# A change to a kernel

A Trainium2 kernel in Tile. Each change is traced through the code before it is run; then its result is given, and at the end why.

## The reference

~~~python
import numpy as np
import jax
import jax.numpy as jnp
def _softmax(x, axis=-1):
    return jax.nn.softmax(x, axis=axis)
def _gelu(x):
    return jax.nn.gelu(x, approximate=True)
def _silu(x):
    return jax.nn.silu(x)
def _sigmoid(x):
    return jax.nn.sigmoid(x)
def _layernorm(x, axis=-1, eps=1e-05):
    m = jnp.mean(x, axis=axis, keepdims=True)
    v = jnp.var(x, axis=axis, keepdims=True)
    return (x - m) / jnp.sqrt(v + eps)
def _scatter_add(tgt, idx, src, axis=0):
    return tgt.at[idx].add(src)
def _segment_sum(src, seg, n):
    return jax.ops.segment_sum(src, seg, n)
kernel_name = 'mk_adaln_d1_jaxref_r4_b07c2d'
def setup_inputs(seed: int=0):
    np.random.seed(seed)
    _w = jnp.asarray
    def _L0_attn_setup():
        import jax, jax.numpy as jnp
        import numpy as np
        B, P, D = (8, 256, 256)
        H, N = (16, 64)
        key = jax.random.key(seed)
        k1, k2, k3 = jax.random.split(key, 3)
        inputs = jax.random.normal(k1, (B, P, D), dtype=jnp.float32)
        w_qkv = jax.random.normal(k2, (H, 3, D, N), dtype=jnp.float32) * 0.05
        w_o = jax.random.normal(k3, (N * H, D), dtype=jnp.float32) * 0.05
        return {'inputs': inputs, 'w_qkv': w_qkv, 'w_o': w_o}
    _L0_attn_in = _L0_attn_setup()
    def _L0_ffn_setup():
        import jax, jax.numpy as jnp
        import numpy as np
        B, S, HID, DFF, E, K = (4, 512, 256, 1024, 8, 512)
        key = jax.random.key(seed)
        ks = jax.random.split(key, 4)
        sc_h = 1.0 / np.sqrt(HID)
        sc_f = 1.0 / np.sqrt(DFF)
        return {'x': jax.random.normal(ks[0], (B, S, HID), jnp.float32), 'router_w': jax.random.normal(ks[1], (HID, E), jnp.float32) * sc_h, 'router_b': jnp.zeros((E,), jnp.float32), 'w1': jax.random.normal(ks[2], (E, HID, DFF), jnp.float32) * sc_h, 'b1': jnp.zeros((E, DFF), jnp.float32), 'w2': jax.random.normal(ks[3], (E, DFF, HID), jnp.float32) * sc_f, 'b2': jnp.zeros((E, HID), jnp.float32)}
    _L0_ffn_in = _L0_ffn_setup()
    _L0_c = _w((lambda *s: np.random.randn(*s).astype(np.float32) * 0.05)(8, 256))
    _L0_wmod = _w((lambda *s: np.random.randn(*s).astype(np.float32) * 0.05)(256, 6 * 256) * 256 ** (-0.5))
    _d = {'L0_attn_inputs': _L0_attn_in['inputs'], 'L0_attn_w_qkv': _L0_attn_in['w_qkv'], 'L0_attn_w_o': _L0_attn_in['w_o'], 'L0_ffn_router_w': _L0_ffn_in['router_w'], 'L0_ffn_router_b': _L0_ffn_in['router_b'], 'L0_ffn_w1': _L0_ffn_in['w1'], 'L0_ffn_b1': _L0_ffn_in['b1'], 'L0_ffn_w2': _L0_ffn_in['w2'], 'L0_ffn_b2': _L0_ffn_in['b2'], 'L0_c': _L0_c, 'L0_wmod': _L0_wmod}
    _x0 = _d['L0_attn_inputs']
    _d['L0_attn_inputs'] = jax.random.normal(jax.random.fold_in(jax.random.key(seed), 1), (8, 1024, 256), dtype=_x0.dtype)
    del _x0
    return _d
def reference(L0_attn_inputs, L0_attn_w_qkv, L0_attn_w_o, L0_ffn_router_w, L0_ffn_router_b, L0_ffn_w1, L0_ffn_b1, L0_ffn_w2, L0_ffn_b2, L0_c, L0_wmod):
    def _L0_attn_ref(inputs, w_qkv, w_o):
        import jax, jax.numpy as jnp
        import numpy as np
        B, P, D = (8, 256, 256)
        H, N = (16, 64)
        proj = jnp.einsum('bpv,havn->bhapn', inputs, w_qkv)
        q = proj[:, :, 0]
        k = proj[:, :, 1]
        v = proj[:, :, 2]
        head_dim = q.shape[-1]
        scale = 1.0 / jnp.sqrt(jnp.asarray(head_dim, dtype=jnp.float32))
        scores = jnp.einsum('bhqn,bhkn->bhqk', q, k) * scale
        attn = jax.nn.softmax(scores, axis=-1)
        out = jnp.einsum('bhqk,bhkn->bhqn', attn, v)
        b, h, p, n = out.shape
        concat = out.transpose(0, 2, 1, 3).reshape(b, p, h * n)
        return jnp.einsum('bpi,ij->bpj', concat, w_o)
    def _L0_ffn_ref(x, router_w, router_b, w1, b1, w2, b2):
        import jax, jax.numpy as jnp
        import numpy as np
        B, S, HID, DFF, E, K = (4, 512, 256, 1024, 8, 512)
        b, s, h = x.shape
        xf = x.reshape(-1, h)
        logits = xf @ router_w + router_b
        scores = jax.nn.softmax(logits, axis=-1)
        G, idx = jax.lax.top_k(scores.T, K)
        toks = xf[idx]
        h1 = jax.nn.relu(jnp.einsum('ekh,ehf->ekf', toks, w1) + b1[:, None, :])
        eo = jnp.einsum('ekf,efh->ekh', h1, w2) + b2[:, None, :]
        contrib = (eo * G[..., None]).reshape(-1, h)
        y = jnp.zeros_like(xf).at[idx.reshape(-1)].add(contrib)
        return y.reshape(b, s, h)
    x = L0_attn_inputs
    mod = (_silu(L0_c) @ L0_wmod).reshape(L0_c.shape[0], 6, 1, -1)
    sa, ca, ga, sb, cb, gb = (mod[:, 0], mod[:, 1], mod[:, 2], mod[:, 3], mod[:, 4], mod[:, 5])
    ga = (2 * (ga >= 0) - 1) * jnp.maximum(jnp.abs(ga), 0.25)
    gb = (2 * (gb >= 0) - 1) * jnp.maximum(jnp.abs(gb), 0.25)
    h = _layernorm(x, axis=-1) * (1 + ca) + sa
    x = x + ga * _L0_attn_ref(h, L0_attn_w_qkv, L0_attn_w_o)
    h = _layernorm(x, axis=-1) * (1 + cb) + sb
    x = x + gb * _L0_ffn_ref(h, L0_ffn_router_w, L0_ffn_router_b, L0_ffn_w1, L0_ffn_b1, L0_ffn_w2, L0_ffn_b2)
    return x
_drawn_inputs = setup_inputs
def setup_inputs(seed=0):
    import zlib
    import numpy as np
    out = dict(_drawn_inputs(seed))
    spreads = {'L0_ffn_router_b': (0.0, 2.0), 'L0_ffn_b1': (0.0, 2.0), 'L0_ffn_b2': (0.0, 2.0)}
    factors = {'L0_attn_w_qkv': 3.036, 'L0_attn_w_o': 3.014}
    for name, (base, spread) in spreads.items():
        noise = np.random.default_rng([zlib.crc32(name.encode()), seed]).standard_normal(out[name].shape)
        drawn = base * np.exp(spread * noise) if base else spread * noise
        out[name] = jnp.asarray(drawn.astype(out[name].dtype))
    for name, factor in factors.items():
        out[name] = (out[name] * factor).astype(out[name].dtype)
    return out
~~~

## The kernel

This version passes the check below. Parts that the changes do not touch are left out, as marked.

~~~python
from contextlib import ExitStack
import concourse.bass as bass
import concourse.tile as tile
from concourse import mybir
from concourse._compat import with_exitstack
from concourse.masks import make_identity, make_upper_triangular
F32 = mybir.dt.float32
BF16 = mybir.dt.bfloat16
F16 = mybir.dt.float16
I32 = mybir.dt.int32
U16 = mybir.dt.uint16
AF = mybir.ActivationFunctionType
ALU = mybir.AluOpType
AX = mybir.AxisListType
PSUM = bass.MemoryType.PSUM
DRAM = bass.MemoryType.DRAM
P = 128
# ... lines 18 to 34 left out
):
    nc = tc.nc
    B, S, D = x.shape
    H, _, _, N = w_qkv.shape
    E, _, F = w1.shape
# ... lines 40 to 44 left out
    QB = 512
    FC = F // P
    KT = K // P
# ... lines 48 to 50 left out
    const = ctx.enter_context(tc.tile_pool(name="const", bufs=1))
# ... lines 52 to 54 left out
    ones = const.tile([P, P], F32, name="ones")
    nc.gpsimd.memset(ones, 1.0)
# ... lines 57 to 59 left out
    rb = const.tile([P, E], F32, name="rb")
    three = const.tile([P, P], BF16, name="three")
    nc.vector.memset(three, 0.0)
    for j in range(2):
        nc.vector.memset(three[j * N : j * N + 3, :], 1.0)
# ... lines 65 to 83 left out
    def keep_on(dst, n):
        for _ in range(n):
            nc.tensor.matmul(
                dst, three, three.unsqueeze(1).to_broadcast([P, 4, P]), start=True, stop=True
            )
    def rstd_of(pool, mv, n, name, eng=nc.gpsimd):
# ... lines 90 to 92 left out
        nc.gpsimd.tensor_tensor(rs, ve, mhalf[:, :1].to_broadcast([P, n]), ALU.pow)
# ... lines 94 to 101 left out
    NSU = B * NP * 2
    PB = 16
    QH = QB // 2
# ... lines 105 to 107 left out
    work = attn.enter_context(tc.tile_pool(name="work", bufs=2))
    small = attn.enter_context(tc.tile_pool(name="small", bufs=4))
    ps_s = attn.enter_context(tc.tile_pool(name="ps_s", bufs=2, space=PSUM))
    ps_b = attn.enter_context(tc.tile_pool(name="ps_b", bufs=1, space=PSUM))
    ps_av = attn.enter_context(tc.tile_pool(name="ps_av", bufs=1, space=PSUM))
    ps_m = attn.enter_context(tc.tile_pool(name="ps_m", bufs=1, space=PSUM))
# ... lines 114 to 138 left out
    for i in range(NT // 2):
        t = work.tile([P, 2, D], F32, tag="p", name=f"x_first{i}", bufs=PB)
        x_first.append(t)
# ... lines 142 to 152 left out
    def late_loads():
# ... lines 154 to 159 left out
        nc.sync.dma_start(rb, router_b.rearrange("(o e) -> o e", o=1).to_broadcast([P, E]))
# ... lines 161 to 163 left out
    def mod_silu():
        pt = ps_m.tile([P, KC, B], F32, tag="mm", name="pt")
# ... lines 166 to 171 left out
    def mod_columns():
# ... lines 173 to 180 left out
        nc.scalar.activation(modT[:, KC:, :], pm[:, KC:, :], AF.Identity, bias=ones[:, :1])
    def mod_rows(i):
        if i == 0:
            mod_row.append(work.tile([B, 4 * D], F32, tag="rb", name="mrow", bufs=1))
        mrow = mod_row[0]
        pr = bank([B, 2 * D], f"pr{i}")
        for k in range(KC):
            nc.tensor.matmul(
                pr, sT[:, k, :], wm[1 + i][:, k, :], start=(k == 0), stop=(k == KC - 1)
            )
        mod_row.append(pr)
    def mod_copy(i):
        nc.scalar.copy(mod_row[0][:, 2 * i * D : (2 * i + 2) * D], mod_row.pop())
# ... lines 194 to 197 left out
    def gate_side(i, j):
# ... lines 199 to 202 left out
        sizes.append(side)
    def gate_size(i, j):
        g = mod_row[0][:, i * D : (i + 1) * D]
        op, bound = ((ALU.max, 0.25), (ALU.min, -0.25))[j]
        size = small.tile([B, D], F32, tag="at", name=f"size{i}_{j}", bufs=2)
        nc.gpsimd.tensor_scalar(size, g, bound, 1.0, op0=op, op1=ALU.mult)
        nc.gpsimd.tensor_mul(size, size, sizes.pop())
        sizes.append(size)
    def gate_add(i):
        g = mod_row[0][:, i * D : (i + 1) * D]
        nc.gpsimd.tensor_add(g, sizes.pop(0), sizes.pop(0))
    def search_consts(k):
        pool = nc.gpsimd
        if k == 0:
            t = small.tile([P, E, NCT], F32, tag="at", name="whole", bufs=2)
# ... lines 218 to 232 left out
        pool.tensor_copy(
            mine_of[:, : ND * E].rearrange("p (k e) -> p k e", e=E),
            own.unsqueeze(1).to_broadcast([P, ND, E]),
# ... lines 236 to 241 left out
    tops, turned, rows_of, less, probs, sums, avs = {}, {}, {}, {}, {}, {}, {}
    oT_d = [dram.tile([NP, P, S], F32, name=f"oT_d{b}") for b in range(B)]
    steps = {}
    def at(g, where, f, *args):
        steps.setdefault((g, where), []).append((f, args))
    def run(g, where):
        for f, args in steps.pop((g, where), ()):
            f(*args)
    ln_x = {}
    early = [(ps_s, "s")] * 2 + [(ps_m, "mm"), (ps_av, "av")] + [
        (ps_b, "less"), (ps_m, "mm"), (ps_av, "av")
    ] * 3 + [(ps_m, "mm"), (ps_av, "av"), (ps_av, "av")]
    def bank(shape, name):
        pool, tag = early.pop(0) if early else (ps_m, "mm")
        return pool.tile(shape, F32, tag=tag, name=name)
# ... lines 257 to 275 left out
    def ln_out(b, t):
        if t == 0:
            hTs[b] = work.tile([P, KC, S], F32, tag="hT", name=f"hT{b}")
        xt = ln_x.pop((b, t))[0]
# ... lines 280 to 305 left out
    def half_turns(srcs, name):
        pt = ps_s.tile([P, 2, QB], F32, tag="s", name=name)
# ... lines 308 to 356 left out
    def scores_mm(u, c):
        b, p, h = unit(u)
        qt, kt = qks[b, p, 0], qks[b, p, 1]
        ps = ps_s.tile([P, 2, QB], F32, tag="s", name=f"s{u}_{c}")
        n = P if c < NT // 2 else N
        for k in range(0, P, n):
            for j in range(2):
                r = slice(j * N, (j + 1) * N)
                nc.tensor.matmul(
                    ps[k : k + n, j, :], kt[r, c * P + k : c * P + k + n],
                    qt[r, h * QB : (h + 1) * QB], start=True, stop=True,
                )
        return ps
    def scores_out(u, c, ps):
        probs[u, c] = work.tile([P, 2, QB], F32, tag="p", name=f"p{u}_{c}", bufs=PB)
        nc.scalar.copy(probs[u, c], ps)
    def scores_max(u, c, ps):
        if c == 0:
            return
        if c == 1:
            tops[u] = work.tile([P, 2, QB], F32, tag="top", name=f"top{u}", bufs=1)
        nc.vector.tensor_tensor(tops[u], probs[u, 0] if c == 1 else tops[u], ps, ALU.max)
    def max_turn(u):
        top = tops.pop(u)
        turned[u] = ps_b.tile([P, 2, 8, N], F32, tag="less", name=f"tt{u}")
# ... lines 382 to 388 left out
    def split_max(u):
        tt = turned.pop(u)
# ... lines 391 to 397 left out
        whole, rest = (nm[:, i, :].rearrange("p (j t) -> p j t", j=2) for i in range(2))
        nc.vector.tensor_copy(part[0], whole)
        nc.vector.tensor_sub(rest, whole, part[0])
        nc.vector.tensor_copy(part[1], rest)
        nc.vector.tensor_sub(part[2], rest, part[1])
    def max_rows(u):
        pn = ps_m.tile([P, QB], BF16, tag="mm", name=f"pn{u}")
# ... lines 405 to 410 left out
        rows_of[u] = work.tile([P, QB], BF16, tag="nr", name=f"nr{u}")
        nc.scalar.copy(rows_of[u], pn)
    def max_spread(u):
        less[u] = ps_b.tile([P, 2, QB], F32, tag="less", name=f"less{u}")
        rows = rows_of.pop(u)
        for j in range(2):
            r = slice(j * N, (j + 1) * N)
            nc.tensor.matmul(less[u][:, j, :], three[r, :], rows[r, :], start=True, stop=True)
    def subtract(u, c):
        nc.vector.tensor_tensor(probs[u, c], probs[u, c], less[u], ALU.add)
    def exp_of(u, c):
        nc.scalar.activation(probs[u, c], probs[u, c], AF.Exp)
    def values_mm(u, c):
        b, p, h = unit(u)
        if c == 0:
            avs[u] = ps_av.tile([P, QB], F32, tag="av", name=f"av{u}")
# ... lines 427 to 433 left out
    def values_out(u):
# ... lines 435 to 440 left out
        nc.scalar.copy(oTs[b, p][:, h * QB : (h + 1) * QB], avs.pop(u))
    def add_up(u, i):
        pts = [probs.pop((u, 2 * i + k)) for k in range(2)]
        if i == 0:
            sums[u] = work.tile([P, 2, QB], F32, tag="acc", name=f"acc{u}")
# ... lines 446 to 451 left out
    def den_out(u):
        pd = ps_m.tile([P, QH], F32, tag="mm", name=f"pd{u}")
        den_mm(pd, sums.pop(u))
        den_store(u, pd)
    def den_mm(pd, src, start=True, stop=True):
        for j in range(2):
            for i in range(2):
                r = (2 * j + i) * 32
                nc.tensor.matmul(
                    pd[r : r + 32, :], ones[:, :32], src[:, j, i * QH : (i + 1) * QH],
                    start=start, stop=stop, tile_position=(0, r),
                )
    def den_store(u, pd):
# ... lines 465 to 467 left out
        if (b, p) == (B - 1, NP - 2):
            dst = den_d[b, p, h] = dram.tile([2, QB], F32, name=f"den_d{b}_{p}_{h}")
        else:
            if h == 0:
                den_d[b, p] = dram.tile([2, S], F32, name=f"den_d{b}_{p}")
            dst = den_d[b, p][:, h * QB : (h + 1) * QB]
        nc.sync.dma_start(dst.rearrange("j (i q) -> j i q", i=2), den[::32, :])
    dens = {}
    def den_load(b, p):
        dens[b, p] = small.tile([P, 2 * S // P], F32, tag="dq", name=f"dq{b}_{p}", bufs=2)
        nc.sync.dma_start(
            dens[b, p], den_d.pop((b, p)).rearrange("j s -> (j s)").rearrange("(p c) -> p c", p=P)
        )
    def den_inv(b, p):
        nc.vector.reciprocal(dens[b, p], dens[b, p])
        rd = dram.tile([2, S], F32, name=f"rden_d{b}_{p}")
        nc.sync.dma_start(
            rd.rearrange("j s -> (j s)").rearrange("(p c) -> p c", p=P), dens.pop((b, p))
        )
        rden_d[b, p] = rd
    def den_spread(b, p):
        dens[b, p] = work.tile([P, S], F32, tag="rb", name=f"rb{b}_{p}", bufs=1)
        rd = rden_d.pop((b, p))
        for j in range(2):
            nc.sync.dma_start(
                dens[b, p][j * N : (j + 1) * N, :], rd[j : j + 1, :].to_broadcast([N, S])
            )
    def den_mul(b, p):
        oT = oTs.pop((b, p))
        nc.gpsimd.tensor_tensor(oT, oT, dens.pop((b, p)), ALU.mult)
# ... lines 498 to 502 left out
    raw = {}
    def half_load(h):
        d = tail["dq", h] = small.tile([P, 2 * QB // P], F32, tag="dq", name=f"dq_half{h}", bufs=2)
# ... lines 506 to 508 left out
    def half_inv(h):
        nc.vector.reciprocal(tail["dq", h], tail["dq", h])
        rd = tail["rd", h] = dram.tile([2, QB], F32, name=f"rden_half{h}")
# ... lines 512 to 514 left out
    def half_spread(h):
        t = tail["rb", h] = work.tile([P, QB], F32, tag="rb", name=f"rb_half{h}", bufs=1)
        for j in range(2):
            nc.sync.dma_start(
                t[j * N : (j + 1) * N, :], tail["rd", h][j : j + 1, :].to_broadcast([N, QB])
            )
    def half_mul(h):
        at_hand[B - 1, NP - 2] = oTs[B - 1, NP - 2]
        half = oTs[B - 1, NP - 2][:, h * QB : (h + 1) * QB]
        nc.gpsimd.tensor_tensor(half, half, tail["rb", h], ALU.mult)
    def tail_set():
# ... lines 526 to 529 left out
        nc.sync.dma_start(tail["gate"], mod_d[B - 1 : B, :D].to_broadcast([P, D]))
# ... lines 531 to 537 left out
    def tail_gates():
        w = wo[:, 4:, :]
        nc.vector.tensor_tensor(
            w, w, tail["gate"].unsqueeze(1).to_broadcast([P, NP - 4, D]), ALU.mult
# ... lines 542 to 559 left out
    def part_out(t):
        if "part" not in tail:
            tail["part"] = work.tile([P, 4, D], F32, tag="ot", name="part")
        po = ps_m.tile([P, D], F32, tag="mm", name=f"part{t}")
# ... lines 564 to 570 left out
    def fill(t, p0, p1):
        if not pos:
            for i in range(2):
                po = ps_s.tile([P, 2, QB], F32, tag="s", name=f"po_last{i}")
# ... lines 575 to 577 left out
    def late_den(u, cs=(), acc=True, start=True):
        if start:
            tail["pd"] = ps_m.tile([P, QH], F32, tag="mm", name=f"pd{u}")
        for c in cs:
            den_mm(tail["pd"], probs.pop((u, c)), start=(start and c == cs[0]), stop=False)
        if acc:
            den_mm(tail["pd"], sums.pop(u), start=False)
# ... lines 585 to 587 left out
    def late_spread(u):
        rb = tail["rb"] = ps_m.tile([P, QB], F32, tag="mm", name=f"rb{u}")
        for i in range(2):
            nc.tensor.matmul(
                rb[:, i * QH : (i + 1) * QH], tail["pick"][:, i, :], tail["den"],
                start=True, stop=True,
            )
    def late_mul(u):
        b, p, h = unit(u)
        at_hand[b, p] = oTs[b, p]
        half = oTs[b, p][:, h * QB : (h + 1) * QB]
        nc.vector.tensor_mul(half, half, tail["rb"])
# ... lines 600 to 622 left out
    def add_norm(t):
        row, rs, mv = o_h[B - 1, t]
        if t in by_pool:
            h2, (plus, times) = row[:, :D], (mods[B - 1][:, m, :] for m in range(2))
# ... lines 627 to 630 left out
            nc.gpsimd.tensor_add(h2, h2, plus)
# ... lines 632 to 638 left out
    def out_load(b, t):
        if t == 0:
            mods[b] = work.tile([P, 3, D], F32, tag="mod", name=f"mod{b}", bufs=1)
            nc.sync.dma_start(
                mods[b].rearrange("p m d -> p (m d)"),
                mod_d[b : b + 1, :].to_broadcast([P, 3 * D]),
# ... lines 645 to 651 left out
    def out_proj(pool, b, t):
        n = f"{b}_{t}"
        po = pool.tile([P, D], F32, tag="mm", name=f"po{n}")
        ot = o_t.pop((b, t))
# ... lines 656 to 662 left out
    def out_add(b, t):
        n = f"{b}_{t}"
        po = o_t.pop((b, t))
        x1 = o_x[b, t]
        tmp = small.tile([P, D], F32, tag="at", name=f"at{n}", bufs=2)
# ... lines 668 to 675 left out
    def out_norm(b, t):
# ... lines 677 to 679 left out
        x1 = o_x.pop((b, t))[:, 0, :]
# ... lines 681 to 687 left out
    def out_turn(pool, b, t, tag="mm"):
# ... lines 689 to 704 left out
    def out_route(pool, b, t, tag="mm"):
        pl = pool.tile([P, 2, E], F32, tag=tag, name=f"pl{b}_{t}")
        route_rows(pl, o_x.pop((b, t)), range(2))
# ... lines 708 to 716 left out
    def logits(b, t, pl):
        n = f"{b}_{t}"
        lg = small.tile([P, 2, E], F32, tag="lg", name=f"lg{n}", bufs=2)
        nc.vector.tensor_add(lg, pl, rb.unsqueeze(1).to_broadcast([P, 2, E]))
# ... lines 721 to 737 left out
        if b == B - 1:
            to_table(b, t, nc.vector)
    def to_table(b, t, eng):
        ex, den = o_x.pop((b, t))
        ct, ci = divmod(b * NT + t, KT)
        eng.tensor_tensor(
            scores[:, ci : ci + 2, :, ct], ex, den.unsqueeze(2).to_broadcast([P, 2, E]), ALU.mult
        )
    def out_store(b, t):
        if b < B - 1:
            to_table(b, t, nc.gpsimd)
        tt = b * NT + t
        for i in range(2):
            row = o_h.pop((b, t + i))
            ct, ci = divmod(tt + i, KT)
            nc.gpsimd.tensor_copy(row[:, D:], scores[:, ci, :, ct])
            nc.sync.dma_start(rows_d[(tt + i) * P : (tt + i + 1) * P, :ROW], row)
            nc.sync.dma_start(h2_d[(tt + i) * P : (tt + i + 1) * P, :], row[:, :D])
    def gates(b):
        nc.sync.dma_start(
            rows_d[b * S : (b + 1) * S, ROW:], gb_d[b : b + 1, :].to_broadcast([S, D])
        )
    def last_mods():
        b = B - 1
        mods[b] = small.tile([P, 2, D], F32, tag="lnx", name=f"mod{b}", bufs=2)
        nc.sync.dma_start(
            mods[b].rearrange("p m d -> p (m d)"), mod_d[b : b + 1, D:].to_broadcast([P, 2 * D])
        )
    def raw_load():
        t = small.tile([P, 2, D], F32, tag="lnx", name="raw", bufs=2)
        t = t.rearrange("p m d -> p (m d)")
        w = 2 * E
# ... lines 770 to 776 stand in the diff
            nc.sync.dma_start(
                raw["mod"][:, m], mod_d[B - 1, (m + 1) * D : (m + 2) * D].rearrange("(k p) -> p k", p=P)
            )
    def raw_weights():
        for m in range(2):
            nc.gpsimd.tensor_tensor(
                raw["rw"][:, :, m], rw, raw["mod"][:, m].unsqueeze(2).to_broadcast([P, KC, E]),
                ALU.mult,
            )
        all_k = raw["rw"].rearrange("p k m e -> p k (m e)")
        nc.gpsimd.tensor_add(raw["sum"], all_k[:, 0], all_k[:, 1])
# ... lines 788 to 799 stand in the diff
    for i in (2, 0):
        at(-1, "m1", qk_task, 0, 0, i)
    at(-1, "m1", ln_out, 0, 2)
    for t in range(3, NT // 2):
        at(0, "m1", ln_out, 0, t)
    at(0, "m1", v_task, 0, 0, 0)
    for i in (1, 3):
        at(i // 2, "m1", qk_task, 0, 0, i)
    for t in (1, 2):
        at(t + 1, "m1", v_task, 0, 0, t)
    for b in range(B):
        for p in range(NP):
            P0 = 8 * (b * NP + p)
            for i, g in enumerate((-7, -6, -5, -2)):
                if P0:
                    at(P0 + g, "m1", qk_task, b, p, i)
            if p % 2 == 0:
                for t, g in enumerate((-9, -3, -1, 5)):
                    if P0 or g > 0:
                        at(P0 + g, "m1", v_task, b, p // 2, t)
            if b == B - 1 and p >= NP - 2:
                continue
            d = 2
            at(P0 + 17 + d, "load", den_load, b, p)
            at(P0 + 18 + d, "post", den_inv, b, p)
            at(P0 + 19 + d, "load", den_spread, b, p)
            at(P0 + 20 + d, "pool", den_mul, b, p)
        if b + 1 < B:
            for t in range(NT):
                g = 64 * (b + 1) + 18 + 8 * t
                late = 0
                if b + 1 == B - 1:
# ... lines 832 to 835 left out
                at(g, "m2", out_proj, ps_m, b, t)
                at(g + 1, "add", out_add, b, t)
                at(g + 1, "sum", out_sum, b, t)
                at(g + 2, "post", out_stats, b, t)
                at(g + 3, "pool", out_norm, b, t)
                if t % 2:
                    g += 6 - late
                    at(g, "turn", out_turn, None, b, t - 1)
                    at(g + 1, "head", out_route, ps_m, b, t - 1)
                    at(g + 2, "post", out_exp, b, t - 1)
                    at(g + 4, "post", out_score, b, t - 1)
                    at(g + 5, "pool", out_store, b, t - 1)
    for u in range(NSU - 2):
        at(4 * u + (13 if u < NSU - 3 else 11), "m2", den_out, u)
    for b in range(B):
        at(64 * b + 30, "load", gates, b)
    for i in range(2):
        at(4 + i, "m1", mod_rows, i)
        at(4 + i, "m2", mod_copy, i)
    gate_steps = [(mod_plus,)]
    for i in (0, 3):
        for j in range(2):
            gate_steps += [(gate_side, i, j), (gate_size, i, j)]
        gate_steps.append((gate_add, i))
    for k, f in enumerate(gate_steps):
        at(7 + k, "pool", *f)
    at(7 + len(gate_steps), "load", mod_store)
    for k in range(2):
        at(20 + 2 * k, "pool", search_consts, k)
    G = 4 * NSU
    at(G - 56, "load", tail_set)
    for p in range(4):
        at(G - 51 + 4 * p, "pool", tail_gate, p)
    at(G - 9, "load", tail_load)
# ... lines 870 to 877 stand in the diff
        at(G + g, "load", half_load, h)
        at(G + g + 1, "post", half_inv, h)
        at(G + g + 2, "load", half_spread, h)
        at(G + g + 3, "pool", half_mul, h)
    at(G, "post", tail_gates)
    at(G, "m1", fill, 0, 0, 4)
    at(G + 1, "m1", fill, 0, 4, 6)
    at(G + 1, "m2", late_den, NSU - 2, range(4, NT))
    at(G + 2, "post", late_inv, NSU - 2)
    at(G + 2, "m1", fill, 0, 6, 7)
    at(G + 2, "m1", fill, 1, 0, 4)
    at(G + 3, "m1", late_spread, NSU - 2)
    at(G + 3, "post", late_mul, NSU - 2)
    at(G + 3, "m1", fill, 1, 4, 7)
    for t in range(2):
        at(G + 4, "m1", fill, t, 7, 8)
        at(G + 4, "pool", add_x, t)
    at(G + 4, "pool", part_add)
    at(G + 5, "m1", late_den, NSU - 1, range(4, 6), False)
    at(G + 5, "pool", add_norm, 0)
    engines = mybir.EngineType
    ctx.enter_context(
        tc.manual_schedule(engines={engines.PE, engines.Activation, engines.DVE})
    )
    with tc.manual_schedule():
        first_loads()
        late_loads()
        spin = ps_b.tile([P, 2, QB], F32, tag="less", name="spin")
        spin = spin[:, 0, :].rearrange("p (i m) -> p i m", i=4)
        keep_on(spin, 2)
        mod_silu()
        keep_on(spin, 5)
# ... lines 910 to 916 left out
        keep_on(spin, 2)
# ... lines 918 to 923 left out
        while g < 4 * NSU + LAG or steps:
# ... lines 925 to 936 left out
            if turns:
                max_turn(u - 1)
                split_max(u - 1)
                if exps and not behind:
                    exp_of(*exps.pop(0))
# ... lines 942 to 950 left out
            for _ in range((0, 2, 2, 2)[gm]):
                if subs:
                    subtract(*subs.pop(0))
            run(g, "add")
            run(g, "sum")
            for ucp in fresh:
                scores_max(*ucp)
                if subs:
                    subtract(*subs.pop(0))
            for uc in subs:
                subtract(*uc)
            run(g, "m1")
# ... lines 963 to 995 left out
        def turn_two():
            pt = ps_b.tile([P, 2, 2 * D], F32, tag="less", name="pth_two")
# ... lines 998 to 1001 left out
        def turn_last(i, t, pool, tag):
# ... lines 1003 to 1005 left out
        def route_in(rows):
            if 0 in rows:
                last["pl", 2] = ps_b.tile([P, 4, E], F32, tag="less", name="pl_four")
            for i in rows:
                for k in range(KC):
                    for m in range(2):
                        nc.tensor.matmul(
                            last["pl", 2][m * N : (m + 1) * N, i, :],
                            turned_rows[:, i, k, m * N : (m + 1) * N],
                            raw["rw"][:, k, 1] if i == 3 else rw[:, k, :],
                            start=(k == 0), stop=(k == KC - 1),
                        )
        def keep_warm(n):
            if "spin" not in last:
                last["spin"] = ps_m.tile([P, 4, P], F32, tag="mm", name="spin_last")
            keep_on(last["spin"], n)
        def route(t, pool, tag):
            last["pl", t] = pool.tile([P, 2, E], F32, tag=tag, name=f"pl{b}_{t}")
            route_rows(last["pl", t], o_x.pop((b, t)), range(2))
        softs = {}
        def logits_of(k, t, n):
            w = spare[:, k * 80 : (k + 1) * 80]
            lg = w[:, : n * E].rearrange("p (i e) -> p i e", e=E)
            nm, den = (w[:, m : m + n] for m in (64, 72))
            softs[k] = lg, nm, den
            wide = [P, n, E]
            if n == 2:
                nc.vector.tensor_add(lg, last["pl", t], rb.unsqueeze(1).to_broadcast(wide))
            else:
                nc.vector.tensor_add(
                    lg[:, :3], last["pl", t][:, :3], rb.unsqueeze(1).to_broadcast([P, 3, E])
                )
                nc.vector.scalar_tensor_tensor(
                    lg[:, 3], last["pl", t][:, 3], raw["rs"], raw["plus"], op0=ALU.mult, op1=ALU.add
                )
            nc.vector.tensor_reduce(nm, lg, AX.X, ALU.max)
            nc.vector.tensor_tensor(lg, lg, nm.unsqueeze(2).to_broadcast(wide), ALU.subtract)
        def raw_scale():
            row, rs, mv = o_h[b, NT - 1]
            raw["rs"] = rs
            nc.vector.scalar_tensor_tensor(
# ... lines 1047 to 1053 stand in the diff
            row, rs, mv = o_h[b, NT - 1]
            h2, (plus, times) = row[:, :D], (mods[b][:, m, :] for m in range(2))
            nc.scalar.activation(
                h2, tail["x"][:, NT - 1, :], AF.Identity, scale=rs, bias=raw["less"]
            )
            nc.gpsimd.tensor_mul(h2, h2, times)
            nc.gpsimd.tensor_add(h2, h2, plus)
            o_h[b, NT - 1] = row
        def exp_all(k):
            nc.scalar.activation(softs[k][0], softs[k][0], AF.Exp)
        def scores_of(k, ts):
            lg, nm, den = softs[k]
            nc.vector.tensor_reduce(den, lg, AX.X, ALU.add)
            nc.vector.reciprocal(den, den)
            if len(ts) == 2:
                ct, ci = divmod(b * NT + ts[0], KT)
                nc.vector.tensor_tensor(
                    scores[:, ci : ci + 2, :, ct], lg,
                    den.unsqueeze(2).to_broadcast([P, 2, E]), ALU.mult,
                )
                return
            first = b * NT // KT
            pair = scores[:, 2:4, :, first : first + 2].rearrange("p i e c -> p i c e")
            nc.vector.tensor_tensor(
                pair, lg.rearrange("p (i c) e -> p i c e", i=2),
                den.rearrange("p (i c) -> p i c", i=2).unsqueeze(3).to_broadcast([P, 2, 2, E]),
                ALU.mult,
            )
        u = NSU - 1
        for f, *args in (
            (add_norm, 1), (late_inv, u), (fill, 2, 0, NP), (turn, 0, ps_av, "av"),
            (late_spread, u), (route, 0, ps_b, "less"), (add_x, 2), (late_mul, u),
            (add_norm, 2), (fill, 4, 4, NP), (logits_of, 0, 0, 2), (exp_all, 0),
# ... lines 1087 to 1093 stand in the diff
            (exp_all, 2),
            (scores_of, 2, (2, 6, 3, 7)), (out_store, b, 0), (out_store, b, 2),
            (out_store, b, 4), (out_store, b, 6),
        ):
            f(*args)
    assert not steps, sorted(steps)
    attn.close()
    ew1 = ctx.enter_context(tc.tile_pool(name="ew1", bufs=4))
    fr = ctx.enter_context(tc.tile_pool(name="first_rows", bufs=1))
    ew2 = ctx.enter_context(tc.tile_pool(name="ew2", bufs=4))
    first_rows = [fr.tile([P, D], F32, name=f"first_row{j}") for j in range(KT)]
    ex_w = {}
    def room(e):
        ex_w[e] = (
            ew1.tile([P, KC, F], F32, tag="w1", name=f"w1_{e}"),
            ew2.tile([P, FC, D], F32, tag="w2", name=f"w2_{e}"),
        )
    def load_w1(e):
        nc.sync.dma_start(ex_w[e][0], w1[e].rearrange("(k p) f -> p k f", p=P))
    def load_w2(e, eng=nc.sync):
        eng.dma_start(ex_w[e][1], w2[e].rearrange("(f p) d -> p f d", p=P))
    def load_expert(e):
        room(e)
        load_w1(e)
        load_w2(e)
    for e in range(4):
        room(e)
    for e in range(4):
        load_w2(e, nc.scalar if e in (1, 2) else nc.sync)
    for e in range(4):
        load_w1(e)
    rt = ctx.enter_context(tc.tile_pool(name="route", bufs=1))
# ... lines 1126 to 1142 left out
    nc.sync.dma_start(
        b2_sb.rearrange("p e d -> p (e d)"),
        b2.rearrange("(o e) d -> o (e d)", o=1).to_broadcast([P, E * D]),
    )
    none = rt.tile([P, 1], I32, name="none")
    with tc.tile_pool(name="search", bufs=2) as se, tc.tile_pool(
        name="pos", bufs=1
    ) as po_, tc.tile_pool(name="se_ps", bufs=2, space=PSUM) as sps, tc.tile_pool(
        name="pos_ps", bufs=1, space=PSUM
    ) as pps:
# ... lines 1153 to 1162 left out
        for dst, shape, pattern, mult in (
            (iota_lo, [P, LO], [[1, LO]], 0), (iota_hi, [P, HI], [[1, HI]], 0),
            (part, [P, 1], [[0, 1]], 1), (first, [P, KT, C], [[P, KT], [P * KT, C]], 0),
        ):
            i = counters[dst.name] = po_.tile(shape, I32, name=f"i_{dst.name}")
            nc.gpsimd.iota(i, pattern=pattern, base=0, channel_multiplier=mult)
        nc.gpsimd.memset(none, 0)
        p_sc = [pps.tile([P, KT // 2, P], F32, name=f"p_sc{h}") for h in range(2)]
        for i in range(KT):
            nc.tensor.transpose(
                p_sc[i // 2][:, i % 2, :], scores[:, i].rearrange("p e c -> p (e c)"), ident
            )
        with tc.manual_schedule():
            bits = [t.rearrange("p i t -> p (i t)").bitcast(I32) for t in p_sc]
# ... lines 1177 to 1195 left out
            def firsts():
                nc.scalar.copy(
                    first.rearrange("p (k c) r -> p k c r", k=KT),
                    counters[first.name].unsqueeze(3).to_broadcast([P, KT, C, R]),
# ... lines 1200 to 1206 left out
            def search(key, nb, least, beside):
# ... lines 1208 to 1213 left out
                for s in range(nb // 3):
# ... lines 1215 to 1242 left out
                    for f, *args in beside[s : s + 1]:
                        f(*args)
                    base = se.tile([P, NS + 1], F32, tag="base", name=f"base{n}")
                    nc.vector.tensor_scalar(
                        base, upto if bit else upto_h, float(1 << bit) / (NS + 1), cand[:, :1],
                        op0=ALU.mult, op1=ALU.add,
                    )
                    cnt = se.tile([P, ND, E], BF16, tag="cnt", name=f"cnt{n}")
                    nc.vector.tensor_copy(cnt, pt)
                    nc.tensor.matmul(
                        pc[:, : ND * E], ones_b, cnt.rearrange("p k e -> p (k e)"),
                        start=True, stop=True,
                    )
                    ge = se.tile([P, ND * E + NA], F32, tag="ge", name=f"ge{n}")
                    num = se.tile([P, 1], F32, tag="num", name=f"num{n}")
                    nc.vector.scalar_tensor_tensor(
                        ge, pc, float(K), mine_of, op0=ALU.is_ge, op1=ALU.mult, accum_out=num
                    )
                    cand = se.tile([P, NS + 1], F32, tag="cand", name=f"cand{n}")
                    nc.vector.scalar_tensor_tensor(
                        cand, num.to_broadcast([P, NS + 1]), float(1 << bit), base,
                        op0=ALU.mult, op1=ALU.add,
                    )
                return cand[:, :1]
            t_top = search(top, 30 - LB, 0, (
                (low_bits, 0), (low_bits, 1), (low_short,), (folded,), (ready,),
            ))
            key = po_.tile([P, K], U16, name="key")
            more = po_.tile([P, K], U16, name="more")
            nc.vector.tensor_scalar(
                more, top, t_top, float((1 << 16) - 1), op0=ALU.is_gt, op1=ALU.mult
            )
# ... lines 1275 to 1280 stand in the diff
            count = po_.tile([P, 2], F32, name="count")
            nc.vector.tensor_scalar(gt, key, thr, None, op0=ALU.is_gt)
            nc.scalar.activation(spare, gt, AF.Copy, accum_out=count[:, :1])
            nc.vector.tensor_scalar(eq, key, thr, None, op0=ALU.is_equal)
            nc.scalar.activation(spare, eq, AF.Copy, accum_out=count[:, 1:])
            p_of = [pps.tile([P, KT, P], BF16, name=f"p_of{j}") for j in range(2)]
            for j, mask in enumerate((gt, eq)):
                for i in range(KT):
                    nc.tensor.transpose(p_of[j][:, i, :], mask[:, i * P : (i + 1) * P], ident_b)
                nc.vector.tensor_copy(of[:, j, :, :C], p_of[j][:, :, :C])
            for j in range(2):
                nc.vector.tensor_scalar(
                    many[:, j, :], ones_b, count[:, j : j + 1], None, op0=ALU.mult
                )
            for j in range(2):
                nc.scalar.copy(of[:, j, :, C:], p_of[j][:, :, C:])
    ew = ctx.enter_context(tc.tile_pool(name="ework", bufs=2))
    ps_ids = ctx.enter_context(tc.tile_pool(name="ps_ids", bufs=1, space=PSUM))
    ps_x = ctx.enter_context(tc.tile_pool(name="ps_x", bufs=2, space=PSUM))
    ps_h = ctx.enter_context(tc.tile_pool(name="ps_h", bufs=3, space=PSUM))
    ps_o = ctx.enter_context(tc.tile_pool(name="ps_o", bufs=2, space=PSUM))
    out_rows = out.rearrange("b s d -> (b s) d")
    chosen = {}
    scatters = []
    ordered = {engines.PE, engines.Activation, engines.DVE}
    ranks = []
    early_row = []
    def fetch(row, table, at):
        nc.gpsimd.indirect_dma_start(
            out=row, out_offset=None, in_=table,
            in_offset=bass.IndirectOffsetOnAxis(ap=at, axis=0),
        )
    def count_up(cols):
        if not ranks:
            ranks.extend(ps_x.tile([P, KT, P], F32, tag="px", name=f"rank{j}") for j in range(2))
        for j, before in enumerate((((0, earlier_h),), ((0, whole_h), (1, earlier_h)))):
            out_j, of_j = ranks[j][:, :, cols], of[:, j, :, cols]
            nc.tensor.matmul(out_j, upto_b, of_j, start=True, stop=False)
            for i in range(KT - 1):
                rest = [P, KT - 1 - i, cols.stop - cols.start]
                nc.tensor.matmul(
                    out_j[:, i + 1 :], ones_b, of_j[:, i : i + 1].to_broadcast(rest),
                    start=False, stop=False,
                )
            for m, mask in before:
                nc.tensor.matmul(
                    out_j, many[:, m, :],
# ... lines 1328 to 1334 stand in the diff
                src = t.rearrange("p i (e c) -> p i e c", c=C)[:, :, e - (1 if e else 0)]
                put(
                    half[:, e].rearrange("p (i c) r -> p i c r", i=KT),
                    src.unsqueeze(3).to_broadcast([P, KT, C, R]),
                )
    def places(es):
        cols = slice(es.start * C, es.stop * C)
        n = cols.stop - cols.start
        at = []
        for j in range(2):
            t = ew.tile([P, KT, n], F32, tag=f"at{j}", name=f"at{j}_{es.start}", bufs=1)
            nc.vector.tensor_tensor(t, ranks[j][:, :, cols], of[:, j, :, cols], ALU.mult)
            at.append(t)
        slot = ew.tile([P, KT, n], I32, tag="slot", name=f"slot{es.start}", bufs=1)
# ... lines 1349 to 1354 stand in the diff
        ):
# ... lines 1356 to 1361 stand in the diff
            [P, KT * C, n // R, R]
        )
    def entries(e, numbers=True):
        at_hi = ew.tile([P, KT * C, HI], BF16, tag="at_hi", name=f"at_hi{e}")
        ids = ew.tile([P, KT * C, 2 * HI], BF16, tag="ids", name=f"ids{e}")
        hot = ew.tile([P, KT * C, LO], BF16, tag="hot", name=f"hot{e}")
        many_hi, many_lo = [P, KT * C, HI // R, R], [P, KT * C, LO // R, R]
        in_runs = lambda t: t.rearrange("p m (g r) -> p m g r", r=R)
        nc.vector.tensor_tensor(
            in_runs(at_hi), hi[:, e].unsqueeze(2).to_broadcast(many_hi), spread(iota_hi, HI),
            ALU.is_equal,
        )
        nc.vector.tensor_tensor(
            in_runs(ids[:, :, :HI]), in_runs(at_hi),
            first.unsqueeze(2).to_broadcast(many_hi), ALU.mult,
        )
        chosen[e] = hot, ids, at_hi
        if numbers:
            tokens(e)
        n = KT * C // 2 if e == 0 else KT * C
        for i in range(0, KT * C, n):
            s = slice(i, i + n)
            nc.vector.tensor_tensor(
                in_runs(hot[:, s]), spread(iota_lo, LO)[:, s],
                lo[:, e, s].unsqueeze(2).to_broadcast([P, n, LO // R, R]), ALU.is_equal,
            )
    def tokens(e):
        hot, ids, at_hi = chosen[e]
        nc.scalar.mul(ids[:, :, HI:], at_hi, part)
        chosen[e] = hot, ids
    def choose(e):
        hot, ids = chosen[e]
# ... lines 1394 to 1405 left out
    def gather(e):
# ... lines 1407 to 1420 left out
        for j in range(KT):
# ... lines 1422 to 1426 left out
            rows.append(row)
# ... lines 1428 to 1442 left out
    def inner(e, f, t0=0, n=K):
        tok, rows, xT, h1 = chosen[e]
        ph = ps_h.tile([P, n], F32, tag="ph", name=f"ph{e}_{f}_{t0}")
        for k in range(KC):
            nc.tensor.matmul(
                ph, ex_w[e][0][:, k, f * P : (f + 1) * P], xT[:, k, t0 : t0 + n],
                start=(k == 0), stop=(k == KC - 1),
            )
        nc.scalar.activation(
            h1[:, f, t0 : t0 + n], ph, AF.Relu, bias=b1_sb[:, e, f : f + 1]
        )
    def outer(e, j):
# ... lines 1455 to 1471 left out
                    mybir.DependencyInfo(
                        mybir.DependencyClass.Sync, mybir.DependencyReason.DATA
                    ),
                    reason="behind this tile's bias and the expert before",
                )
            return
        nc.vector.tensor_add(eo, po, b2_sb[:, e, :])
        weigh(eo, eo, e, j)
        scatters.append(send(eo, e, j))
    def weigh(eo, src, e, j):
        rows = chosen[e][1]
        nc.vector.scalar_tensor_tensor(
            eo, src, rows[j][:, D + e : D + e + 1], rows[j][:, ROW:], op0=ALU.mult, op1=ALU.mult
        )
    def send(eo, e, j):
        tok = chosen[e][0]
        return nc.gpsimd.indirect_dma_start(
            out=out_rows,
            out_offset=bass.IndirectOffsetOnAxis(ap=tok[:, j : j + 1], axis=0),
            in_=eo, in_offset=None, compute_op=ALU.add,
        )
    def bias_alone(e, j):
        eo = ew.tile([P, D], F32, tag="eo", name=f"eb{e}_{j}", bufs=4)
        weigh(eo, b2_sb[:, e, :], e, j)
        scatters.append(send(eo, e, j))
    with tc.manual_schedule():
        fetch(first_rows[0], h2_d, none)
        row = ew.tile([P, WIDE], F32, tag="row0", name="erow0_0")
        nc.gpsimd.memset(row[:, :1], 0.0)
        early_row.append(row)
        count_up(slice(0, C))
        places(slice(0, 1))
# ... lines 1504 to 1515 stand in the diff
        with tc.manual_schedule(engines=set(ordered) if e == E - 1 else None):
            cuts = {0: (0, P, 2 * P, K), E - 1: (0, K // 2, K)}.get(e, (0, K))
            spans = [(t0, t1 - t0) for t0, t1 in zip(cuts, cuts[1:])]
            if e == 0:
                turn(0, *spans[0])
                digits_of((2, 3, 4))
            if 0 < e < E - 1:
                if e == 1:
                    digits_of((5, 6, 7))
                entries(e + 1)
            for k, (t0, n) in enumerate(spans):
                whole = FC if (e, k) != (E - 1, 1) else FC - 3
                for f in range(whole):
                    inner(e, f, t0, n)
                    if e == 0 and t0 + n < K and f == FC // 2:
                        turn(0, *spans[k + 1])
                        if k == 0:
                            entries(1, False)
                    if e == 0 and t0 + n == K and f == 0:
                        tokens(1)
                    if t0 + n == K and e + 1 < E:
                        if f == FC // 2:
                            choose(e + 1)
                        if f == FC // 2 + 1:
                            gather(e + 1)
                if e == E - 1 or t0 + n == K:
                    for j in range(t0 // P if e == E - 1 else 0, (t0 + n) // P):
                        for f in range(whole, FC):
                            inner(e, f, j * P, P)
                        outer(e, j)
                        if e + 1 < E and j == 2:
                            turn(e + 1)
# ... lines 1548 to 1556 left out
def kernel(**inputs):
# ... lines 1558 to 1564 left out
    for name in _INS:
        a = _np.ascontiguousarray(inputs[name])
        arrays[f"in_{name}_dram"] = a
        args.append(nc.dram_tensor(f"in_{name}_dram", a.shape, _mybir.dt.from_np(a.dtype), kind="ExternalInput").ap())
    for i, (shape, dtype) in enumerate(_OUTS):
        dt = _mybir.dt.from_np(_np.dtype(dtype))
        args.append(nc.dram_tensor(f"out_{i}_dram", shape, dt, kind="ExternalOutput").ap())
# ... lines 1572 to 1576 left out
~~~

## The check

Each version is built for the chip and then run in the instruction-level simulator with its race detector on. The run must end, and the outputs must be finite and agree with the reference within bounds. A version can fail by a data race, a semaphore race, a deadlock, NaN or inf, wrong values, a read of memory that it has not written, or a refusal by the build. The simulator fills memory that was never written with NaN and refuses most reads of bytes that still belong to an earlier tile. Tile gives a tile its slot at its first write; tiles of one tag take their slots in the order in which the code first writes them, while other ready work may be reordered; a deadlock over slots is found when the kernel is built.

## Change 1, to the kernel above

~~~diff
--- before.py
+++ after.py
@@ -770,7 +770,7 @@
         raw["mod"] = t[:, : 2 * KC].rearrange("p (m k) -> p m k", m=2)
         raw["rw"] = t[:, 32 : 32 + KC * w].rearrange("p (k m e) -> p k m e", k=KC, m=2)
         raw["sum"] = t[:, 96 : 96 + w]
-        raw["rb"] = t[:, 128 : 128 + w]
+        raw["rb"] = t[:, 128 : 128 + E]
         raw["plus"] = t[:, 160 : 160 + E]
         raw["less"] = t[:, 192 : 193]
         for m in range(2):
@@ -788,12 +788,10 @@
         for k in range(2, KC):
             nc.gpsimd.tensor_add(raw["sum"], raw["sum"], all_k[:, k])
     def raw_sum():
-        raw["pr"] = ps_m.tile([P, 2 * E], F32, tag="mm", name="pr_raw")
+        raw["pr"] = ps_s.tile([P, 2 * E], F32, tag="s", name="pr_raw")
         nc.tensor.matmul(raw["pr"], ones, raw["sum"], start=True, stop=True)
     def raw_rest():
-        pr = raw.pop("pr")
-        nc.vector.tensor_add(raw["rb"][:, :E], pr[:, :E], rb)
-        nc.vector.tensor_copy(raw["rb"][:, E:], pr[:, E:])
+        nc.vector.tensor_add(raw["rb"], raw["pr"][:, :E], rb)
     for t, g in enumerate((36, 40, 44, 52)):
         for b in range(1, B):
             ln_task(b, t, 64 * (b - 1) + g)
@@ -870,8 +868,6 @@
     at(G - 2, "load", last_mods)
     at(G - 56, "load", raw_load)
     at(G - 50, "pool", raw_weights)
-    at(G - 36, "m1", raw_sum)
-    at(G - 36, "pool", raw_rest)
     for t, g in zip((4, 5, 6, 7), (-5, -3, -2, -1)):
         at(G + g, "m1", part_out, t)
     for h, g in ((0, -2), (1, 0)):
@@ -1047,7 +1043,7 @@
                 raw["less"], mv[:, 0, 0:1], -1.0, rs, op0=ALU.mult, op1=ALU.mult
             )
             nc.vector.scalar_tensor_tensor(
-                raw["plus"], raw["rb"][:, E:], raw["less"], raw["rb"][:, :E],
+                raw["plus"], raw["pr"][:, E:], raw["less"], raw["rb"],
                 op0=ALU.mult, op1=ALU.add,
             )
         def raw_row():
@@ -1087,7 +1083,7 @@
             (scores_of, 0, (0, 1)), (add_x, 4), (fill, 5, 4, NP), (add_norm, 4), (add_x, 5),
             (fill, 6, 4, NP), (add_x, 6), (add_norm, 5), (fill, 3, 0, NP), (add_norm, 6),
             (add_x, 3), (fill, 7, 4, NP), (turn, 4, ps_av, "av"), (turn_two,), (add_x, 7),
-            (add_norm, 3), (turn_last, 3, 7, ps_s, "s"),
+            (add_norm, 3), (turn_last, 3, 7, ps_s, "s"), (raw_sum,), (raw_rest,),
             (route, 4, ps_m, "mm"), (turn_last, 2, 3, ps_av, "av"), (route_in, (0, 1)),
             (logits_of, 1, 4, 2), (raw_scale,), (route_in, (3,)), (route_in, (2,)),
             (exp_all, 1), (raw_row,), (scores_of, 1, (4, 5)), (logits_of, 2, 2, 4),
@@ -1275,6 +1271,11 @@
             nc.vector.scalar_tensor_tensor(key, top, t_top, low, op0=ALU.is_equal, op1=ALU.mult)
             nc.vector.tensor_tensor(key, key, more, ALU.max)
             thr = search(key, LB, 1, ())
+            for _ in range(4):
+                nc.tensor.matmul(
+                    p_sc[0], three, three.unsqueeze(1).to_broadcast([P, KT // 2, P]),
+                    start=True, stop=True,
+                )
             gt = po_.tile([P, K], BF16, name="gt")
             eq = po_.tile([P, K], BF16, name="eq")
             spare = po_.tile([P, K], BF16, name="spare")
@@ -1328,7 +1329,7 @@
                     mask[:, cols].unsqueeze(1).to_broadcast([P, KT, cols.stop - cols.start]),
                     start=False, stop=(m == j),
                 )
-    digit_of = []
+    digit_of, paced = [], []
     def digits_of(es, low=None):
         for half, t, put in zip((hi, lo), digit_of[-1], (nc.vector.tensor_copy, low or nc.scalar.copy)):
             for e in es:
@@ -1349,6 +1350,7 @@
         nc.vector.scalar_tensor_tensor(
             slot, at[0], -1.0, at[1], op0=ALU.add, op1=ALU.add
         )
+        paced.extend((*at, slot))
         whole = []
         for i, (op, by) in enumerate(
             ((ALU.arith_shift_right, LO.bit_length() - 1), (ALU.bitwise_and, LO - 1))
@@ -1356,6 +1358,7 @@
             t = ew.tile([P, KT, n], I32, tag=f"int{i}", name=f"int{i}_{es.start}", bufs=1)
             nc.vector.tensor_single_scalar(t, slot, by, op=op)
             whole.append(t)
+        paced.extend(whole)
         digit_of.append(whole)
     def spread(t, n):
         return t.rearrange("p (g r) -> p g r", r=R).unsqueeze(1).to_broadcast(
@@ -1504,12 +1507,24 @@
         digits_of((0,))
         entries(0)
         count_up(slice(C, E * C))
+        spin = ps_h.tile([P, QB], F32, tag="ph", name="spin_e")
+        wide = spin.rearrange("p (i m) -> p i m", i=4)
+        keep_on(wide, 2)
         choose(0)
+        keep_on(wide, 1)
         gather(0)
-        spin = ps_h.tile([P, QB], F32, tag="ph", name="spin_e")
-        keep_on(spin.rearrange("p (i m) -> p i m", i=4), 14)
+        keep_on(wide, 4)
+        paced.clear()
         places(slice(1, E))
         digits_of((1,))
+        for t in paced:
+            t = t[:, : KT // 2].rearrange("p i n -> p (i n)")
+            if t.dtype == F32:
+                n = t.shape[-1]
+                nc.tensor.matmul(spin[:, :n], ones, t, start=True, stop=True)
+            else:
+                t = t.bitcast(BF16)
+                nc.tensor.matmul(spin[:, : t.shape[-1]], three, t, start=True, stop=True)
         row = hi[:, 1].rearrange("p m r -> p (m r)")
         nc.tensor.matmul(spin[:, : KT * C * R], three, row, start=True, stop=True)
     for e in range(E):
~~~

### Trace

1. The hunks, in order.
 - `raw_load`: `raw["rb"]` shrinks from 2E to E columns.
 - `raw_sum`/`raw_rest`: `pr_raw` moves from `ps_m` tag "mm" to `ps_s` tag "s". `raw_rest` keeps one add, and the tile stays in `raw["pr"]`.
 - Schedule: the two calls at G - 36 go.
 - `raw_scale`: reads `raw["pr"][:, E:]` in PSUM and `raw["rb"]`.
 - Final list: `(raw_sum,), (raw_rest,)` come after `(turn_last, 3, 7, ps_s, "s")`.
 - Search: four bf16 matmuls into `p_sc[0]` after `thr`.
 - `paced`: collects `at0`, `at1`, `slot`, `int0`, `int1`.
 - Before the expert loop: `spin` is created earlier, `keep_on` is split 2/1/4, and five matmuls read the paced tiles.

2. Slots of tag "s". `ps_s` has bufs=2. At the end `po_last0` and `po_last1` hold both, then `turn_last(3, 7)` takes one and `pr_raw` the next. Could `pr_raw` wait on a reader that comes later in PE or DVE order? The `add_x` calls run for 0, 1, 2, 4, 5, 6, 3, 7, and `(add_x, 7)` stands before `turn_last`. Every printed consumer of the `po_last` tiles is therefore issued earlier, and no printed entry after `raw_sum` takes "s". `turn` and `turn_two` name "av" and "less". No cycle appears. The mapping inside `fill` is left out, but all eight `add_x` calls precede.

3. Data for `raw_sum`. `raw["sum"]` is written by `raw_weights` at G - 50 on gpsimd and lives in columns 96:112 of the "lnx" tile. `raw["rb"]` is now 128:136, `plus` 160:168, `less` 192, with no overlap. The tile already had to live until `raw_scale` because of `plus`. Tag "lnx" has bufs=2 and holds `raw` and the last `mod`, as before.

4. Operands. `raw_rest` adds `pr[:, :8]` (PSUM) and `rb` (SBUF) into SBUF. `raw_scale` takes `pr[:, 8:16]` from PSUM, the [P,1] scalar `less`, and `raw["rb"]` from SBUF. Each has a single PSUM tensor input, which the Trainium skill's PSUM page allows for VectorE. The arithmetic is pr_E * less + (pr_0 + rb), the same value as before. `raw_rest` precedes `raw_scale` in the list, so the read has its writer.

5. Removed calls at G - 36. They freed one "mm" tile and left no reader behind: `raw.pop("pr")` is gone and `raw["pr"]` is set by the later `raw_sum`. `steps` loses two entries and nothing waits for them.

6. Matmuls into `p_sc[0]`. The output is [128, 2, 128] F32 = 1024 bytes, one bank; the moving operand is `three` broadcast to [128, 2, 128]. Is `p_sc[0]` still needed? `bits` views it for `top` and `low`; `low` is consumed by `key` before `search(key, LB, 1, ())`. Printed lines after `thr` read `key`, `thr`, `gt`, `eq` and `p_of`. `p_of0` and `p_of1` are separate named tiles in the bufs=1 pool. Earlier reads of `bits` are tracked accesses of the same tile, so the write waits for them. The result is unread. `three` is a const tile, fully written by the memset to 0.0 and then ones.

7. `spin` moved up. `ps_h` has bufs=3 and nothing else takes "ph" before the expert loop, so `spin` gets a slot at once. `ranks` hold both `ps_x` slots; `spin` does not touch them. `wide` is [P, 4, 128] = 512 columns, one bank.

8. Contents of `paced`. `places(slice(0, 1))` appends five tiles, then `paced.clear()` drops them, so no tile replaced under its bufs=1 tag is read. `places(slice(1, E))` has C = 16 (64 token tiles over KT = 4), so n = 112, and appends `at0`, `at1` (F32 [128,4,112]), `slot`, `int0`, `int1` (I32). `paced` is defined before `places` is called.

9. First trips, `at0` and `at1`: `t[:, :2]` becomes [128, 224] F32, `ones` is F32, output `spin[:, :224]`. The values are rank times a 0/1 mask, finite. These trips close on `t.dtype == F32` with matching operands.

10. Third trip, `slot`: [128, 224] I32 bitcast to BF16 gives [128, 448] and output `spin[:, :448]`, within 512 columns. What are the bit patterns? `slot` is `(at[0] + -1.0) + at[1]`. `at[j] = ranks[j] * of[:, j]`, with `of` the transposed `gt`/`eq` masks. For a token neither above nor equal to the threshold both products are 0, so `slot` = -1. About K = 512 of 8192 tokens per expert are chosen, so nearly every entry of columns i = 0 and 1 is -1.

11. int32 -1 is 0xFFFFFFFF. Its two halves are 0xFFFF each: as bf16, sign 1, exponent all ones, mantissa nonzero, which is NaN. Positive slots give a zero high half and a tiny low half, which is harmless.

12. Does the stationary operand mask it? `three` holds 0.0 outside rows 0..2 and 64..66, but 0 times NaN is NaN, and the contraction covers all 128 partitions. Any column with one unchosen token in any partition makes its whole output column NaN. So `spin[:, :448]` becomes NaN in practically every column.

13. Fourth trip, `int0`: `arith_shift_right` of -1 stays -1, so NaN again. Fifth, `int1`: `bitwise_and` with LO - 1 gives a small nonnegative integer, which is finite.

14. Does the NaN reach `out`? The next matmul overwrites `spin[:, : KT * C * R]` with start=True, and nothing printed reads `spin`. Later "ph" tiles in that bank begin with `start=(k == 0)`, which overwrites. The output itself stays clean. The check, however, counts NaN that turns up on the way, and here matmuls take NaN operands and write NaN into PSUM. The older warm-up read of `hi[:, 1]` used converted digits, -1.0 as a number, and never met this.

15. Weighing. The tail move, the `p_sc[0]` matmuls and the earlier `spin` close on the printed lines. The bitcast of int32 -1 to bf16 is nearly certain, since most tokens are unchosen by each expert. The forecast is a NaN inside the kernel, first met at the matmul over `slot`. The remaining doubt is whether a NaN in a never-read PSUM tile counts.

Verdict before the run: it produces NaN or inf (chance of passing: 27 in 100).

### Result

The version produced NaN or inf.

~~~text
NonfiniteError: slot1_27501 has 53840 nan elements, 93.88950892857143%
~~~

## Trying a fix

Steps 10 and 11 found it: `slot1` viewed as [128, 448] bf16 has 57344 elements, and 53840 nan are the 93.8895% printed. By step 13, `int0` carries the same -1. A repair must pace on finite bits; the later `int1` supplies them and follows both tiles.

~~~diff
--- before.py
+++ after.py
@@ -1351,5 +1351,5 @@
             slot, at[0], -1.0, at[1], op0=ALU.add, op1=ALU.add
         )
-        paced.extend((*at, slot))
+        paced.extend(at)
         whole = []
         for i, (op, by) in enumerate(
@@ -1359,5 +1359,5 @@
             nc.vector.tensor_single_scalar(t, slot, by, op=op)
             whole.append(t)
-        paced.extend(whole)
+        paced.extend(3 * whole[1:])
         digit_of.append(whole)
     def spread(t, n):
~~~

`at0` and `at1` are finite products, and `int1` holds integers from 0 to LO - 1, whose halves are zero or tiny positive bf16 patterns. Five matmuls remain, three of them on `int1`, with unchanged shapes and no new tile. The last three now wait for `int1`, which VectorE writes from `slot` without needing TensorE, so no cycle appears. What remains is a fault later in the run that the stop at `slot1` hid; the expert loop is unchanged, so a pass is likely. Chance of passing: 88 in 100.

The patched version passed the check.

The pass shows that the simulator refused no operand of the patched version for NaN; it was not run on a chip. The patch cures the fault. It gives up the separate waits on `slot` and `int0`: three of the five matmuls wait for `int1`, and once it is written nothing but their own queue order separates them. That the halves of `int1` are "tiny positive bf16 patterns" rests on `LO`, whose value is left out. No hunk was tested alone.

## Why change 1 failed

The rule comes from the message: the simulator rejects a matmul operand holding NaN in the type it is read as, even where the product is never read. Before the change the filler matmuls read only `three` and `hi[:, 1]`, whose digits are written by `nc.vector.tensor_copy`, which likely keeps -1 as the number -1.0.

On a chip the NaN would go only to `spin`. No printed line reads it, and later "ph" groups begin with `start=(k == 0)`, which per the Trainium skill's PSUM page overwrites data. Only the checker objects; not run on a chip.

The trace in hindsight. The forecast before the first run was right. Steps 10 and 11 decided it, and both hold: -1 for unchosen tokens, then two 0xFFFF halves per word. The result settles step 15's doubt in part: the checker objected to the NaN operand itself, so whether NaN in unread `spin` counts was never reached. Step 13 (size of `LO`), step 14 (digits kept as -1.0 in `hi`), and steps 2 and 7 (contents of `fill`, `choose` and `gather`) rested partly on left-out lines. The patched version keeps the tail move and the `p_sc[0]` matmuls, which supports their closing in the simulator.

To carry over. When an instruction reads an integer tile through a `bitcast` to a float type, work out the bit patterns of the integers, negative sentinels such as -1 above all, even if the result is never read, as with a filler matmul.
